# A change to a kernel

A Trainium2 kernel in raw Bass. Each change is traced through the code before it is run; then its result is given, and at the end why.

## The inputs

From the reference program:

~~~python
kernel_name = 'mk_adaln_d1_jaxref_r2_f5b9ad'
~~~

The reference program's inputs, by name, type and shape:

~~~text
L0_attn_x: float32 [2, 4096, 512]
L0_attn_win_f: float32 [2048, 512]
L0_attn_wconv_f: float32 [1024, 1, 4]
L0_attn_bconv_f: float32 [1024]
L0_attn_wx_f: float32 [64, 1024]
L0_attn_wdt_f: float32 [1024, 32]
L0_attn_bdt_f: float32 [1024]
L0_attn_Alog_f: float32 [1024, 16]
L0_attn_Dp_f: float32 [1024]
L0_attn_wout_f: float32 [512, 1024]
L0_attn_win_b: float32 [2048, 512]
L0_attn_wconv_b: float32 [1024, 1, 4]
L0_attn_bconv_b: float32 [1024]
L0_attn_wx_b: float32 [64, 1024]
L0_attn_wdt_b: float32 [1024, 32]
L0_attn_bdt_b: float32 [1024]
L0_attn_Alog_b: float32 [1024, 16]
L0_attn_Dp_b: float32 [1024]
L0_attn_wout_b: float32 [512, 1024]
L0_attn_wproj: float32 [512, 1024]
L0_attn_bproj: float32 [512]
L0_ffn_weight: float32 [512, 512]
L0_ffn_bias: float32 [512]
L0_c: float32 [2, 512]
L0_wmod: float32 [512, 3072]
~~~

## The kernel

This version passes the check below. Parts that the changes do not touch are left out, as marked.

~~~python
import concourse.bass as bass
from concourse import mybir
from contextlib import ExitStack
ACT = mybir.ActivationFunctionType
ALU = mybir.AluOpType
AX = mybir.AxisListType
EXP_LN = "natural_log_exp_and_others"
f32 = mybir.dt.float32
u32 = mybir.dt.uint32
f8 = mybir.dt.float8e4
P = 128
D = 512
DI = 1024
N = 16
TAPS = 4
RANK = 32
L = 4096
NB = 2
ROWS = NB * L
T = 512
TT = T // P
KD = D // P
MT = DI // P
NQ = N // 2
POS = MT * NQ
CH_DIR = ROWS // T
CHUNKS = 2 * CH_DIR
CH_SEQ = L // T
HALO = TAPS - 1
W_U = T + HALO
BLK = 32
NBLK = D // BLK
FP6_MAX = 7.5
EPS = 1e-5
GRID = 64.0
TURNED = (1, 5, 9)
ASIDE = (3, 7, 11)
LATE = 3
SIDE = tuple(sorted(TURNED + ASIDE))
STRAIGHT = [n for n in range(N) if n not in SIDE]
NS, NA, NT = len(STRAIGHT), len(ASIDE), len(TURNED)
JOINS = {n: min(n // 2 + LATE, NQ - 1) for n in ASIDE}
HC, HR, HV = 4, 2, 2
AHEAD = 4
GROUP = 32
NG = P // GROUP
assert MT * NS % HC == 0 and MT * NA % HR == 0 and MT * NT % HV == 0
GENERAL = [
# ... lines 49 to 58 left out
OWN_BANK = 2
PER_TILE = [(f"Y{(j - 1) % MT}", (j * NQ,), OWN_BANK) for j in range(MT)]
PER_TILE += [(f"T{j * N + n}", (j * NQ + n // 2 + 1,), OWN_BANK) for j in range(MT) for n in TURNED]
FIRST = {kind: k for k, kind in enumerate("YDZT")}
SCHEDULE = sorted(GENERAL + PER_TILE, key=lambda entry: (entry[1][0], FIRST.get(entry[0][0], len(FIRST))))
EV = len(SCHEDULE)
AT = {name: at for name, at, bank in SCHEDULE}
BANK = {name: bank for name, at, bank in SCHEDULE}
BY_END = [name for name, at, bank in sorted(SCHEDULE, key=lambda entry: entry[1][-1])]
NUM = {name: e for e, name in enumerate(BY_END)}
LAST = {}
# ... lines 70 to 72 left out
MIDWAY = ("Z", "T")
TAKE = {name: at[-1] + (2 if name[0] in MIDWAY + ("U",) else 1) for name, at, bank in SCHEDULE}
assert all(TAKE[name] <= POS - 1 for name in TAKE)
BY_ACT = [name for name in sorted(AT, key=lambda name: (TAKE[name], name[0] not in MIDWAY, NUM[name])) if name[0] != "Y"]
EVA = len(BY_ACT)
NUM_ACT = {name: e for e, name in enumerate(BY_ACT)}
PROLOGUE = (["H0", "H1", "H2", "H3", "U0", "U1", "U2", "C0", "U3", "C1", "U4", "C2", "U5", "C3", "U6", "C4", "U7", "C5",
             "C6", "C7", "X", "K", "D0", "H0'", "H1'", "H2'", "H3'"])
PRO = len(PROLOGUE)
PRO_NUM = {name: e for e, name in enumerate(PROLOGUE)}
assert all(LAST[name][0][0] != "Y" for name in LAST if LAST[name][1])
RING = 2
STATS_POS = 44
C_SCALE, C_SHIFT, C_KEEP, C_KEEP_PREV, MODC = 0, KD, 2 * KD, 2 * KD + 1, 2 * KD + 2
def setup_stage(nc, io, dram):
    with ExitStack() as ctx:
        sb = lambda name, shape, dt=f32: ctx.enter_context(nc.sbuf_tensor(name, shape, dt))
        sem = lambda name: ctx.enter_context(nc.semaphore(name))
# ... lines 91 to 104 left out
        pp = ctx.enter_context(nc.psum_tensor("su_ps", [P, 4, D], f32))
        pm = ctx.enter_context(nc.psum_tensor("su_pm", [P, 3 * KD, NB], f32))
# ... lines 107 to 142 left out
        def _(pool):
# ... lines 144 to 154 left out
            for d in range(2):
                pool.tensor_tensor(wtap[:, d], stack[:].unsqueeze(1).broadcast_to([P, MT * NG, GROUP]),
                                   taps[:, d].unsqueeze(2).broadcast_to([P, MT * NG, GROUP]),
                                   ALU.mult).then_inc(wtap_made, 1)
        @block.scalar
        def _(act):
# ... lines 161 to 193 left out
        def _(dve):
# ... lines 195 to 202 left out
            dve.wait_ge(mod_cols, 1)
            nc.vector.tensor_scalar(size[:], size[:], 0.25, None, ALU.max).then_inc(mod_cols, 1)
            dve.wait_ge(mod_cols, 2)
            by_column = lambda ap: ap.rearrange("p k b -> p b k")
            nc.vector.scalar_tensor_tensor(gain[:, :, 0, :], by_column(sign[:]), -1.0, by_column(size[:]), ALU.add,
                                           ALU.mult).then_inc(mod_cols, 1)
            dve.wait_ge(mod_cols, 3)
            nc.vector.tensor_tensor(gain[:, :, 1, :], gain[:, :, 0, :], bproj[:].unsqueeze(1).broadcast_to([P, NB, KD]),
                                    ALU.mult).then_inc(mod_cols, 1)
            dve.wait_ge(mod_cols, 4)
            for lo, hi, b in ((0, CH_SEQ, 0), (CH_SEQ, 3 * CH_SEQ, 1), (3 * CH_SEQ, CHUNKS + 2, 0)):
# ... lines 214 to 234 left out
def scan_stage(nc, io, dram):
    with ExitStack() as ctx:
        sb = lambda name, shape, dt=f32: ctx.enter_context(nc.sbuf_tensor(name, shape, dt))
        ps = lambda name, shape: ctx.enter_context(nc.psum_tensor(name, shape, f32))
        sem = lambda name: ctx.enter_context(nc.semaphore(name))
# ... lines 240 to 263 left out
        CT = sb("CT", [P, 2, TT, N])
# ... lines 265 to 302 left out
        IN_PLACE = [n for n in STRAIGHT if n % 2]
# ... lines 304 to 306 left out
            def load_x(rows, row0):
                for tt in range(TT):
                    sp.dma_start(xin[:, tt, :], io[rows][bass.ds(row0 + tt * P, P), :]).then_inc(x_loaded, 16)
            def load_wu(d, m):
                sp.dma_start(win_u[:, m % RING].rearrange("p k c -> p (k c)"), io["win"][d, m]).then_inc(wu_loaded[m % RING], 16)
            def load_wt(d, m):
                sp.dma_start(wtap[:, m % RING].rearrange("p j c -> p (j c)"),
                             dram["wtap"][d, m]).then_inc(wt_loaded[m % RING], 16)
            def store_pre(par, m):
                sp.dma_start(dram["pre"][par, m][:, HALO:], pre[:, m % 2, :]).then_inc(pre_stored[m % 2], 16)
            def load_tapped(par, m, place=tapped, there=tapped_loaded):
                rows = dram["pre"][par, m].rearrange("(j c) w -> c j w", c=GROUP)
                for k in range(TAPS):
                    sp.dma_start(place[k * GROUP:(k + 1) * GROUP, :, :], rows[:, :, k:k + T]).then_inc(there, 16)
            def store_hist(par):
                sp.dma_start(dram["pre"][par].rearrange("m p w -> p m w")[:, :, 0:HALO], hist[:]).then_inc(hist_stored, 16)
            def load_comb(d, half):
                sp.dma_start(comb[:, half * TT:(half + 1) * TT, :],
                             dram["comb"][d][:, half * TT * D:(half + 1) * TT * D]).then_inc(comb_loaded[half], 16)
            def load_z(d, j):
                sp.dma_start(win_z[:, j % 2].rearrange("p k c -> p (k c)"), io["win"][d, MT + j]).then_inc(wz_loaded[j % 2], 16)
                sp.dma_start(skip[:, j % 2], dram["skip"][d, j]).then_inc(sk_loaded[j % 2], 16)
            def load_steps(d):
                sp.dma_start(wdt[:], io["wdtT"][d]).then_inc(wdt_loaded, 16)
                sp.dma_start(bdt[:], io["bdt"][:, d, :]).then_inc(wdt_loaded, 16)
# ... lines 332 to 496 left out
        def _(pool):
# ... lines 498 to 512 left out
            def steps(g, m, s, made):
                pool.wait_ge(dl_ln, g + 1)
                pool.tensor_tensor(delta[:, m % 2, :], sp_a[:], sp_r[:], ALU.add).then_inc(delta_made, 1)
                pool.wait_ge(delta_made, g + 1)
                if m == 0:
                    pool.wait_ge(u_made, made)
                pool.tensor_tensor(du[:, m % 2, :], delta[:, m % 2, :], u[:, s, m, :], ALU.mult).then_inc(du_made, 1)
            def finish_u(c, s, m):
                pool.wait_ge(su_sig, c * MT + m + 1)
                v = u[:, s, m, :]
                pool.tensor_tensor(v, v, su[:, m % 2], ALU.mult).then_inc(u_made, 1)
            def finish_z(g):
                pool.wait_ge(sz_sig, g + 1 + Z0)
                pool.tensor_tensor(z[:], z[:], sz[:], ALU.mult).then_inc(z_made, 1)
            def row_shift(c):
                pool.wait_ge(ln_rstd, c + 1)
                pool.tensor_tensor(nb[:], mv[:, :, 0], rstd[:], ALU.mult).then_inc(ln_nb, 1)
            row_shift(0)
            for m in range(MT):
# ... lines 532 to 534 left out
            with pool.Fori(0, CHUNKS // 2) as r:
                for s in range(2):
                    i = r * 2 + s
                    for j in range(MT):
                        g = i * MT + j
                        pool.wait_ge(du_made, g + 1)
                        for q in range(NQ):
# ... lines 542 to 545 left out
                            pool.tensor_tensor(dBu[:, q % AHEAD], Bb[:, 2 * q:2 * q + 2, :],
                                               du[:, j % 2, :].unsqueeze(1).broadcast_to([P, 2, T]),
                                               ALU.mult).then_inc(dBu_made, 1)
                            for n in ASIDE:
                                if q == JOINS[n]:
                                    k = (j * NA + ASIDE.index(n)) % HR
                                    pool.wait_ge(side_saved, side(g, n) + 1 + A0)
                                    if j == 0:
                                        pool.wait_ge(C_loaded[n // 2], i * 16 + 16)
                                    pool.tensor_tensor(hR[:, k, :], hR[:, k, :], Cb[:, n, :], ALU.mult).then_inc(hR_made, 1)
                            if q == 1:
                                finish_z(g - 1)
# ... lines 558 to 569 left out
        def _(act):
            def take_step(made, bank, g, m):
                act.wait_ge(bg_ready, made)
                if not isinstance(g, int) or g > 0:
                    act.wait_ge(delta_made, g)
                act.activation(sp_r[:], bank[:], ACT.Relu, bias=bdt[:, m:m + 1])
                act.activation(sp_a[:], bank[:], ACT.Abs, bias=bdt[:, m:m + 1]).then_inc(bg_free, 1)
            def step_exp(taken):
                act.wait_ge(bg_free, taken)
                act.activation(sp_a[:], sp_a[:], ACT.Exp, scale=-1.0).then_inc(dl_exp, 1)
            def step_ln(g):
                act.wait_ge(dl_exp, g + 1)
                act.activation(sp_a[:], sp_a[:], ACT.Ln, bias=1.0).then_inc(dl_ln, 1)
            def take_hT(made, bank, k, slot, table):
                act.wait_ge(bg_ready, made)
                act.activation(hT[:, slot, k, :], bank[:], ACT.Identity, scale=table[:, C_SCALE + k:C_SCALE + k + 1],
                               bias=table[:, C_SHIFT + k:C_SHIFT + k + 1]).then_inc(bg_free, 1)
            def take_u(made, bank, c, m, stored):
                act.wait_ge(bg_ready, made)
                if m < 2 and not isinstance(c, int):
                    act.wait_ge(out_stored[m], c * 32 + O0)
                act.wait_ge(hist_stored, stored)
                if not isinstance(c, int) or m >= 2:
                    act.wait_ge(pre_stored[m % 2], c * 64 + (m // 2) * 16)
                act.mul(hist[:, m, :], bank[:, T - HALO:T], cur[:, C_KEEP:C_KEEP + 1]).then_inc(hist_made, 1)
                act.copy(pre[:, m % 2, :], bank[:]).then_inc(bg_free, 1)
            def take_conv(made, bank, m, s):
                act.wait_ge(bg_ready, made)
                act.activation(u[:, s, m, :], bank[:], ACT.Identity, bias=bconv[:, m:m + 1]).then_inc(bg_free, 1)
            def u_exp(taken, c, m, s):
                act.wait_ge(bg_free, taken)
                if m >= 2 or not isinstance(c, int) or c > 0:
                    act.wait_ge(u_made, c * MT + m - 1)
                act.activation(su[:, m % 2], u[:, s, m, :], ACT.Exp, scale=-1.0).then_inc(su_exp, 1)
            def u_ln(c, m):
                act.wait_ge(su_exp, c * MT + m + 1)
                act.activation(su[:, m % 2], su[:, m % 2], ACT.Ln, bias=1.0).then_inc(su_ln, 1)
            def u_sigmoid(c, m):
                act.wait_ge(su_ln, c * MT + m + 1)
                act.activation(su[:, m % 2], su[:, m % 2], ACT.Exp, scale=-1.0).then_inc(su_sig, 1)
            def take_z(made, bank, g):
                act.wait_ge(bg_ready, made)
                act.wait_ge(gated, g + 1)
                act.copy(z[:], bank[:])
                act.activation(sz[:], bank[:], ACT.Exp, scale=-1.0).then_inc(bg_free, 1)
            def z_ln(taken, g):
                act.wait_ge(bg_free, taken)
                act.activation(sz[:], sz[:], ACT.Ln, bias=1.0).then_inc(sz_ln, 1)
            def z_sigmoid(g):
                act.wait_ge(sz_ln, g + 1)
                act.activation(sz[:], sz[:], ACT.Exp, scale=-1.0).then_inc(sz_sig, 1)
            def take_dbc(made, bank):
                act.wait_ge(bg_ready, made)
                act.copy(dbc[0:RANK + 2 * N, :], bank[0:RANK + 2 * N, :]).then_inc(bg_free, 1)
            def take_CT(made, bank, slot):
                act.wait_ge(bg_ready, made)
                rows = bank[:].rearrange("p (t n) -> p t n", t=TT)
                act.copy(CT[:, slot], rows[:, :, RANK + N:RANK + 2 * N]).then_inc(bg_free, 1)
            def take_turned(made, bank, n, s):
                act.wait_ge(bg_ready, made)
                for tt in range(TT):
                    ins = act.mul(turned[:, TURNED.index(n), tt * P:(tt + 1) * P], bank[:, tt * P:(tt + 1) * P],
                                  CT[:, s, tt, n:n + 1])
                ins.then_inc(bg_free, 1)
            def take_out(made, bank, c, tt, stored):
                act.wait_ge(bg_ready, made)
                act.wait_ge(out_stored[tt % 2], stored)
                if tt < 2:
                    act.wait_ge(pre_stored[tt], c * 64 + 64)
                act.activation(outev[:, tt % 2, :], bank[:], ACT.Identity, scale=gain[:, tt:tt + 1],
                               bias=gain[:, KD + tt:KD + tt + 1]).then_inc(bg_free, 1)
            def take_yT(g, last_read):
                act.wait_ge(hC_used, straight(g + 1, 0))
                act.wait_ge(bg_ready, last_read)
                act.copy(yt[:], yT[:]).then_inc(yT_taken, 1)
            def rstd_log(c):
                act.wait_ge(ln_stats, c + 1)
                act.activation(rstd[:], mv[:, :, 1], ACT.Ln, bias=eps[:, 0:1]).then_inc(ln_log, 1)
            def rstd_exp(c):
                act.wait_ge(ln_log, c + 1)
                act.activation(rstd[:], rstd[:], ACT.Exp, scale=-0.5).then_inc(ln_rstd, 1)
            def rstd_negate(c):
                act.wait_ge(ln_rstd, c + 1)
                act.mul(minus_rstd[:], rstd[:], -1.0).then_inc(ln_neg, 1)
            def normalize(c, tt):
                act.wait_ge(ln_nb, c + 1)
                act.wait_ge(ln_neg, c + 1)
                act.activation(xin[:, tt, :], xin[:, tt, :], ACT.Identity, scale=minus_rstd[:, tt:tt + 1],
                               bias=nb[:, tt:tt + 1]).then_inc(ln_done, 1)
            def step_dA(g, j, s, n):
                if n >= 3:
                    act.wait_ge(h_made, g * N + (n - 3) + 1 + H0)
                else:
                    before = [k for k in (N - 3, N - 2, N - 1)
                              if dA_bank(*((s, j - 1) if j else (1 - s, MT - 1)), k) == dA_bank(s, j, n)][0]
                    if before in IN_PLACE:
                        act.wait_ge(hC_made, straight(g - 1, before + 1))
                    else:
                        act.wait_ge(h_made, g * N - N + before + 1 + H0)
                act.activation(dA[dA_bank(s, j, n)][:], delta[:, j % 2, :], ACT.Exp,
                               scale=A[:, s, j * N + n:j * N + n + 1]).then_inc(dA_made, 1)
            nc.scalar.preload_act_table_set(EXP_LN)
            act.wait_ge(consts_made, 2)
# ... lines 673 to 793 left out
        def _(pe):
            def bank_free(i, name):
                before, earlier = LAST[name]
                c = i - 1 if earlier else i
                if before[0] == "Y":
                    pe.wait_ge(gated, c * MT + (int(before[1:]) + 2 if before != "Y7" else 1))
                else:
                    pe.wait_ge(bg_free, freed(c, before))
            def bank_free_before(e):
                if e >= 2:
                    pe.wait_ge(bg_free, e - 1)
            def transpose_x(bank, k, c):
                pe.wait_ge(ln_done, c * TT + TT)
                for tt in range(TT):
                    ins = nc.tensor.matmul(bank[:, tt * P:(tt + 1) * P], xin[:, tt, k * P:(k + 1) * P], ident[:],
                                           start=True, stop=True, is_transpose=True, skip_group_check=True)
                ins.then_inc(bg_ready, 1)
            def project_u(bank, c, m, slot, ks):
                per = len(range(m % RING, MT, RING))
                pe.wait_ge(wu_loaded[m % RING], (c * per + m // RING + 1) * 16)
                if m == 0 and not isinstance(c, int):
                    pe.wait_ge(bg_free, freed(c - 2, "H3"))
                for k in ks:
                    ins = nc.tensor.matmul(bank[:], win_u[:, m % RING, k, :], hT[:, slot, k, :],
                                           start=(k == 0), stop=(k == KD - 1))
                if ks[-1] == KD - 1:
                    ins.then_inc(bg_ready, 1)
            def convolve(bank, c, m):
                per = len(range(m % RING, MT, RING))
                pe.wait_ge(wt_loaded[m % RING], (c * per + m // RING + 1) * 16)
                place = tapped
                if isinstance(c, int) and c == 0:
# ... lines 826 to 833 left out
            def project_z(bank, j, slot, loads, ks):
                pe.wait_ge(wz_loaded[j % 2], loads)
                for k in ks:
                    ins = nc.tensor.matmul(bank[:], win_z[:, j % 2, k, :], hT[:, slot, k, :],
                                           start=(k == 0), stop=(k == KD - 1))
                if ks[-1] == KD - 1:
                    ins.then_inc(bg_ready, 1)
            def project_dbc(bank, c, s, ms):
                pe.wait_ge(wx_loaded, c * 16 + 16)
                pe.wait_ge(u_made, c * MT + ms[-1] + 1)
                for m in ms:
                    ins = nc.tensor.matmul(bank[0:RANK + 2 * N, :], wx[:, m, :], u[:, s, m, :],
                                           start=(m == 0), stop=(m == MT - 1))
                if ms[-1] == MT - 1:
                    ins.then_inc(bg_ready, 1)
            def transpose_C(bank):
                for tt in range(TT):
                    ins = nc.tensor.matmul(bank[:, tt * P:(tt + 1) * P], dbc[:, tt * P:(tt + 1) * P], ident[:],
                                           start=True, stop=True, is_transpose=True, skip_group_check=True)
                ins.then_inc(bg_ready, 1)
            def transpose_state(bank, g, j, n):
                pe.wait_ge(h_made, g * N + n + 1 + H0)
                for tt in range(TT):
                    ins = nc.tensor.matmul(bank[:, tt * P:(tt + 1) * P], hV[:, (j * NT + TURNED.index(n)) % HV, tt * P:(tt + 1) * P],
                                           ident[:], start=True, stop=True, is_transpose=True, skip_group_check=True)
                ins.then_inc(bg_ready, 1)
            def project_step(bank, m):
                nc.tensor.matmul(bank[:], wdt[:, m * P:(m + 1) * P], dbc[0:RANK, :],
                                 start=True, stop=True).then_inc(bg_ready, 1)
            def project_out(bank, c, tt, s, ks):
                for k in ks:
                    m = (k + TT) % MT
                    if tt == 0 and k % TT == 0:
                        pe.wait_ge(comb_loaded[m // TT], c * 16 + 16)
                    if tt == 0 and k == 0:
                        pe.wait_ge(gated, c * MT + 1)
                    ins = nc.tensor.matmul(bank[:], comb[:, m, tt * P:(tt + 1) * P], u[:, s, m, :],
                                           start=(k == 0), stop=(k == MT - 1))
                if ks[-1] == MT - 1:
                    ins.then_inc(bg_ready, 1)
            def add_state(product, first):
                for tt in range(TT):
                    ins = nc.tensor.matmul(yT[:, tt * P:(tt + 1) * P], product[:, tt * P:(tt + 1) * P], ident[:],
                                           start=first and tt == 0, stop=False, is_transpose=True, skip_group_check=True)
                return ins
# ... lines 879 to 973 left out
        def _(dve):
            def row_stats(c):
                dve.wait_ge(x_loaded, c * (16 * TT) + 16 * TT)
                if not isinstance(c, int) or c > 0:
                    dve.wait_ge(ln_nb, c)
                for tt in range(TT):
                    ins = nc.vector.bn_stats(stats[:, tt, :], xin[:, tt, :])
                ins.then_inc(ln_bn, 1)
                dve.wait_ge(ln_bn, c + 1)
                nc.vector.memset(pad[:], 0.0)
                for tt in range(TT):
                    ins = nc.vector.bn_aggr(mv[:, tt, :], stats[:, tt, :])
                ins.then_inc(ln_stats, 1)
            def gate(made, bank, g, m, s):
                dve.wait_ge(bg_ready, made)
                dve.wait_ge(z_made, g + 1 + Z0)
                nc.vector.tensor_tensor(u[:, s, m, :], bank[:], z[:], ALU.mult).then_inc(gated, 1)
            def h_free(g, n):
                before = [k for k in STRAIGHT if k < n and k not in IN_PLACE]
                dve.wait_ge(hC_made, straight(g, before[-1] + 1) if before
                            else straight(g - 1, [k for k in STRAIGHT if k not in IN_PLACE][-1] + 1))
# ... lines 995 to 998 left out
            with dve.Fori(0, CHUNKS // 2) as r:
                for s in range(2):
                    i = r * 2 + s
                    for j in range(MT):
                        g = i * MT + j
                        dve.wait_ge(state_kept, g - 6 + K0)
                        for q in range(NQ):
# ... lines 1006 to 1008 left out
                            for k in range(2):
# ... lines 1010 to 1026 left out
                                nc.vector.tensor_tensor_scan(to, dA[dA_bank(s, j, n)][:], dBu[:, q % AHEAD, k, :],
                                                             state[:, c:c + 1], ALU.mult, ALU.add).then_inc(h_made, 1)
                            if q == 1:
                                name = f"Y{(j - 1) % MT}"
                                gate(ready(i, name), bg[OWN_BANK], g - 1, (j - 1) % MT, s if j else 1 - s)
                            own = 2 if 2 * q + 1 in STRAIGHT else 1
                            for k in range(own):
# ... lines 1034 to 1042 left out
                                nc.vector.tensor_tensor(hC[:, (j * NS + STRAIGHT.index(n)) % HC, :], bank[:],
                                                        Cb[:, n, :], ALU.mult).then_inc(hC_made, 1)
                                if k == 0:
                                    dve.wait_ge(h_made, g * N + n + 2 + H0)
# ... lines 1047 to 1060 left out
def final_stage(nc, io, dram, out):
    PAIRS = ROWS // (2 * P)
    HALF = PAIRS // NB
    SLOTS = 4
    with ExitStack() as ctx:
        sb = lambda name, shape, dt=f32: ctx.enter_context(nc.sbuf_tensor(name, shape, dt))
        ps = lambda name, shape: ctx.enter_context(nc.psum_tensor(name, shape, f32))
        sem = lambda name: ctx.enter_context(nc.semaphore(name))
# ... lines 1069 to 1071 left out
        SC, SH, GB, GBB = range(4)
        tab, tmp = sb("f_tab", [P, NB, 4, D]), sb("f_tmp", [P, 2, D])
        wq, wT = sb("f_wq", [P, KD, D]), sb("f_wT", [P, NB, KD, D])
        xr, pf, pb = (sb("f_x", [P, SLOTS, 2, D]), sb("f_pf", [P, SLOTS, KD, 2 * P]), sb("f_pb", [P, SLOTS, KD, 2 * P]))
        turned = sb("f_turned", [P, 2, KD, 2 * P])
        x1, nrm = sb("f_x1", [P, SLOTS, 2, D]), sb("f_nrm", [P, 2, 2, D])
        stats, mv = sb("f_st", [P, 2, 6]), sb("f_mv", [P, 2, 2])
        rstd, minus_rstd, nb = sb("f_rstd", [P, 2]), sb("f_minus_rstd", [P, 2]), sb("f_nb", [P, 2])
        amax, scale, rscale = sb("f_amax", [P, 4 * NBLK]), sb("f_scale", [P, 2, 4 * NBLK]), sb("f_rscale", [P, 4 * NBLK])
        ratio, grid = sb("f_ratio", [P, 4 * D]), sb("f_grid", [P, 4 * D], f8)
        xd, xdT = sb("f_xd", [P, 2, 2, D]), sb("f_xdT", [P, 2, KD, P])
        res = sb("f_res", [P, 2, 2, D])
        eps, below, pad = sb("f_eps", [P, 1]), sb("f_below", [P, 1]), sb("f_pad", [P, 1])
        step_of, least = sb("f_step_of", [P, 1]), sb("f_least", [P, 1])
        spare, act_spare = sb("f_spare", [P, 1]), sb("f_act_spare", [P, 1])
        pt, po, both = ps("f_pt", [P, 2, D]), ps("f_po", [P, 2, 2, D]), ps("f_both", [P, 2, D])
        consts_made, small, wmod_loaded, w_in = sem("f_consts"), sem("f_small"), sem("f_wmodl"), sem("f_win")
        silu_made, cB_made, mod_mm, mod_taken = sem("f_silu"), sem("f_cB_made"), sem("f_mod_mm"), sem("f_mod_taken")
        dstep, tab_made, wq_made = sem("f_dstep"), sem("f_tab_made"), sem("f_wq_made")
        w_ratio, w_grid = sem("f_w_ratio"), sem("f_w_grid")
        wT_mm, wT_made = sem("f_wT_mm"), sem("f_wT_made")
        loaded = [sem(f"f_loaded{k}") for k in range(SLOTS)]
        turned_made, both_made, bias_added, x1_made = sem("f_turned_made"), sem("f_both_made"), sem("f_bias_added"), sem("f_x1_made")
        bn_made, stats_made, log_made, rstd_made = sem("f_bn"), sem("f_stats"), sem("f_log"), sem("f_rstd_made")
        negated, nb_made, nrm_made, scaled, h_made = (sem("f_negated"), sem("f_nb_made"), sem("f_nrm_made"),
                                                      sem("f_scaled"), sem("f_h_made"))
        amax_made, scale_made, rscale_made, ratio_made = (sem("f_amax_made"), sem("f_scale_made"), sem("f_rscale_made"),
                                                          sem("f_ratio_made"))
        grid_made, xd_made, xdT_mm, xdT_made = sem("f_grid_made"), sem("f_xd_made"), sem("f_xdT_mm"), sem("f_xdT_made")
        step_made = sem("f_step_made")
        ffn_mm, res_made = sem("f_ffn_mm"), sem("f_res_made")
        stored = [sem("f_stored0"), sem("f_stored1")]
        block = ctx.enter_context(nc.Block())
        def over_pairs(engine, step):
            for lo, hi in ((4, HALF - 4), (HALF, PAIRS - 4)):
                for r in range(lo - 4, lo):
                    step(r, r % 4, None)
                with engine.Fori(0, (hi - lo) // 4) as q:
                    for a in range(4):
                        step(q * 4 + (lo + a), a, lo // HALF)
            for r in range(PAIRS - 4, PAIRS):
                step(r, r % 4, None)
        batch_of = lambda r, batch: batch if batch is not None else r // HALF
        exists = lambda r: not isinstance(r, int) or 0 <= r < PAIRS
        loads_to = lambda r, a: r * 12 + (48 - 12 * (a % SLOTS))
        stores_to = lambda r, a: r * 8 + (16 - 8 * (a % 2))
        blocks = lambda ap: ap.rearrange("p (b c) -> p b c", c=BLK)
        per_block = lambda ap, n: ap.unsqueeze(2).broadcast_to([P, n, BLK])
        def wait_past(engine, semaphore, value):
            if not isinstance(value, int) or value > 0:
                engine.wait_ge(semaphore, value)
        @block.sync
        def _(sp):
# ... lines 1125 to 1128 left out
            def share(direction, g):
                first = (1 + direction * CH_DIR + g // 2) * KD
                cols = slice(g % 2 * 2 * P, (g % 2 + 1) * 2 * P)
                return dram["part"][first:first + KD, :, cols].rearrange("k p t -> p k t")
            def load(r):
                wait_past(sp, x1_made, r - SLOTS + 1)
                s = r % SLOTS
                sp.dma_start(pf[:, s], share(0, r)).then_inc(loaded[s], 16)
                sp.dma_start(pb[:, s], share(1, PAIRS - 1 - r)).then_inc(loaded[s], 16)
                sp.dma_start(xr[:, s], tiles(io["x"][r * (2 * P):(r + 1) * (2 * P), :])).then_inc(loaded[s], 16)
            def store(r):
                sp.wait_ge(res_made, r + 1)
                sp.dma_start(tiles(out[r * (2 * P):(r + 1) * (2 * P), :]), res[:, r % 2]).then_inc(stored[r % 2], 16)
            load(0)
            sp.dma_start(wmod[:], io["wmod"][:, 3 * D:6 * D].rearrange("(k p) n -> p k n", p=P)).then_inc(wmod_loaded, 16)
            for r in range(1, 4):
                load(r)
            for r in range(PAIRS):
# ... lines 1147 to 1154 left out
        def _(pool):
            pool.memset(ident[:], 0.0).then_inc(consts_made, 1)
            pool.wait_ge(consts_made, 1)
            pool.affine_select(out=ident[:], in_=ident[:], compare_op=ALU.not_equal, fill=1.0, base=0,
                               pattern=[[-1, P]], channel_multiplier=1)
            pool.memset(below[:], -2.0 ** -27)
            pool.memset(step_of[:], GRID / FP6_MAX)
            pool.memset(least[:], GRID * 1e-30)
            pool.memset(eps[:], EPS).then_inc(consts_made, 1)
            pool.wait_ge(tab_made, 1)
            by_row = lambda b, a: tab[:, b, a, :].unsqueeze(1).broadcast_to([P, 2, D])
            def modulate(r, a, b):
                pool.wait_ge(nrm_made, r + 1)
                pool.tensor_tensor(nrm[:, a % 2], nrm[:, a % 2], by_row(b, SC), ALU.mult).then_inc(scaled, 1)
                pool.wait_ge(scaled, r + 1)
                pool.tensor_tensor(nrm[:, a % 2], nrm[:, a % 2], by_row(b, SH), ALU.add).then_inc(h_made, 1)
            def add_bias(r, a, b):
                pool.wait_ge(nrm_made, r + 1)
                x = x1[:, a % SLOTS]
                pool.tensor_tensor(x, x, by_row(b, GBB), ALU.add).then_inc(bias_added, 1)
            def step(r, a, batch):
                pool.wait_ge(grid_made, r + 1)
                wait_past(pool, xdT_mm, 2 * r - 2)
                pool.tensor_tensor(spare[:], eps[:], eps[:], ALU.add)
                pool.tensor_tensor(blocks(xd[:, a % 2].rearrange("p t n -> p (t n)")), blocks(grid[:, 0:2 * D]),
                                   per_block(scale[:, a % 2, 0:2 * NBLK], 2 * NBLK), ALU.mult).then_inc(xd_made, 1)
                if exists(r + 1):
                    add_bias(r + 1, a + 1, batch_of(r + 1, batch))
                if exists(r + 2):
                    modulate(r + 2, a + 2, batch_of(r + 2, batch))
# ... lines 1185 to 1190 left out
        def _(act):
# ... lines 1192 to 1202 left out
            def normalize(r, a):
                act.wait_ge(stats_made, r + 1)
                wait_past(act, nrm_made, r)
                act.activation(rstd[:], mv[:, :, 1], ACT.Ln, bias=eps[:, 0:1]).then_inc(log_made, 1)
                act.wait_ge(log_made, r + 1)
                act.activation(rstd[:], rstd[:], ACT.Exp, scale=-0.5).then_inc(rstd_made, 1)
                act.wait_ge(rstd_made, r + 1)
                act.mul(minus_rstd[:], rstd[:], -1.0).then_inc(negated, 1)
                act.wait_ge(negated, r + 1)
                for t in range(2):
                    ins = act.mul(nb[:, t:t + 1], mv[:, t, 0:1], minus_rstd[:, t:t + 1])
                ins.then_inc(nb_made, 1)
                act.wait_ge(nb_made, r + 1)
                wait_past(act, ratio_made, r - 1)
                for t in range(2):
                    ins = act.activation(nrm[:, a % 2, t, :], x1[:, a % SLOTS, t, :], ACT.Identity, scale=rstd[:, t:t + 1],
                                         bias=nb[:, t:t + 1])
                ins.then_inc(nrm_made, 1)
            def turn(r, a):
                s = a % SLOTS
                act.wait_ge(loaded[s], loads_to(r, a))
                wait_past(act, both_made, r - 1)
                act.copy(turned[:, a % 2], pb[:, s, :, ::-1]).then_inc(turned_made, 1)
            def step(r, a, batch):
# ... lines 1227 to 1232 left out
                act.copy(act_spare[:], eps[:])
                act.activation(grid[:, 0:2 * D], ratio[:, 0:2 * D], ACT.Identity, bias=below[:, 0:1], saturate=False).then_inc(grid_made, 1)
                if exists(r + 2):
                    normalize(r + 2, a + 2)
                for t in range(2):
                    act.wait_ge(xdT_mm, 2 * r + (t + 1))
                    wait_past(act, ffn_mm, r)
                    act.copy(xdT[:, t].rearrange("p k c -> p (k c)"), pt[:, t, :]).then_inc(xdT_made, 1)
            for r in range(3):
                turn(r, r)
            normalize(0, 0)
            normalize(1, 1)
            over_pairs(act, step)
        @block.tensor
        def _(pe):
            pe.wait_ge(consts_made, 2)
            def add_shares(r, a):
                s = a % SLOTS
                pe.wait_ge(loaded[s], loads_to(r, a))
                pe.wait_ge(turned_made, r + 1)
                wait_past(pe, x1_made, r)
                for t in range(2):
                    for k in range(KD):
                        nc.tensor.matmul(both[:, t, k * P:(k + 1) * P], pf[:, s, k, t * P:(t + 1) * P], ident[:],
                                         start=(k == 0), stop=False, is_transpose=True, skip_group_check=True)
                    for k in range(KD):
                        ins = nc.tensor.matmul(both[:, t, k * P:(k + 1) * P], turned[:, a % 2, k, t * P:(t + 1) * P], ident[:],
                                               start=False, stop=(k == KD - 1), is_transpose=True, skip_group_check=True)
                ins.then_inc(both_made, 1)
# ... lines 1262 to 1276 left out
            for k in range(KD):
                if k >= 2:
                    pe.wait_ge(wT_made, k - 1)
                for o in range(KD):
                    ins = nc.tensor.matmul(pt[:, k % 2, o * P:(o + 1) * P], wq[:, o, k * P:(k + 1) * P], ident[:],
                                           start=True, stop=True, is_transpose=True, skip_group_check=True)
                ins.then_inc(wT_mm, 1)
            pe.wait_ge(wT_made, KD)
            def step(r, a, batch):
# ... lines 1286 to 1289 left out
                for t in range(2):
                    wait_past(pe, xdT_made, 2 * r)
                    for k in range(KD):
                        ins = nc.tensor.matmul(pt[:, t, k * P:(k + 1) * P], xd[:, a % 2, t, k * P:(k + 1) * P], ident[:],
                                               start=True, stop=True, is_transpose=True, skip_group_check=True)
                    ins.then_inc(xdT_mm, 1)
                wait_past(pe, res_made, r - 1)
                for t in range(2):
                    pe.wait_ge(xdT_made, 2 * r + (t + 1))
                    for k in range(KD):
                        ins = nc.tensor.matmul(po[:, a % 2, t, :], xdT[:, t, k, :], wT[:, b, k, :],
                                               start=(k == 0), stop=(k == KD - 1))
                ins.then_inc(ffn_mm, 1)
            add_shares(2, 2)
            over_pairs(pe, step)
        @block.vector
        def _(dve):
            steps_done = [0]
            def then_wait(ins):
                steps_done[0] += 1
                ins.then_inc(dstep, 1)
                dve.wait_ge(dstep, steps_done[0])
            dve.wait_ge(consts_made, 2)
            dve.wait_ge(w_in, 16)
            wflat, nw = wq[:].rearrange("p k n -> p (k n)"), KD * NBLK
            wscale = scale[:].rearrange("p a n -> p (a n)")[:, 0:nw]
            then_wait(nc.vector.tensor_reduce(amax[:, 0:nw], blocks(wflat), AX.X, ALU.max, apply_absolute_value=True))
            then_wait(nc.vector.tensor_scalar(wscale, amax[:, 0:nw], GRID / FP6_MAX, GRID * 1e-30, ALU.mult, ALU.max))
            then_wait(nc.vector.reciprocal(rscale[:, 0:nw], wscale))
            nc.vector.tensor_tensor(blocks(ratio[:]), blocks(wflat), per_block(rscale[:, 0:nw], nw), ALU.mult).then_inc(w_ratio, 1)
            dve.wait_ge(w_grid, 1)
            nc.vector.tensor_tensor(blocks(wflat), blocks(grid[:]), per_block(wscale, nw), ALU.mult).then_inc(wq_made, 1)
            def residual(r, a):
                s = a % SLOTS
                dve.wait_ge(loaded[s], loads_to(r, a))
                wait_past(dve, res_made, r - 3)
                dve.wait_ge(both_made, r + 1)
                nc.vector.tensor_tensor(x1[:, s], both[:], xr[:, s], ALU.add).then_inc(x1_made, 1)
                dve.wait_ge(x1_made, r + 1)
                wait_past(dve, stats_made, r)
                for t in range(2):
                    ins = nc.vector.bn_stats(stats[:, t, :], x1[:, s, t, :])
                ins.then_inc(bn_made, 1)
                dve.wait_ge(bn_made, r + 1)
                wait_past(dve, nb_made, r)
                nc.vector.memset(pad[:], 0.0)
                for t in range(2):
                    ins = nc.vector.bn_aggr(mv[:, t, :], stats[:, t, :])
                ins.then_inc(stats_made, 1)
# ... lines 1339 to 1341 left out
            for b in range(NB):
                for a, slot in enumerate((SH, SC, GB)):
                    dve.wait_ge(mod_mm, b * 3 + a + 1)
                    raw = pt[:, (b * 3 + a) % 2, :]
                    if slot == GB:
                        then_wait(nc.vector.tensor_scalar(tmp[:, 0, :], raw, 0.0, 2.0, ALU.is_ge, ALU.mult))
                        then_wait(nc.vector.tensor_scalar(tmp[:, 1, :].bitcast(u32), raw.bitcast(u32), 0x7FFFFFFF, None,
                                                          ALU.bitwise_and))
                        then_wait(nc.vector.tensor_scalar(tmp[:, 1, :], tmp[:, 1, :], 0.25, None, ALU.max))
                        ins = nc.vector.scalar_tensor_tensor(tab[:, b, slot, :], tmp[:, 0, :], -1.0, tmp[:, 1, :],
                                                             ALU.add, ALU.mult)
                        ins.then_inc(mod_taken, 1)
                        dve.wait_ge(mod_taken, b * 3 + a + 1)
                        then_wait(nc.vector.tensor_tensor(tab[:, b, slot + 1, :], tab[:, b, slot, :], row[:],
                                                          ALU.mult))
                    elif slot == SC:
                        nc.vector.tensor_scalar_add(tab[:, b, slot, :], raw, 1.0).then_inc(mod_taken, 1)
# ... lines 1359 to 1362 left out
            for k in range(KD):
                dve.wait_ge(wT_mm, k + 1)
                for b in range(NB):
                    ins = nc.vector.tensor_tensor(wT[:, b, k, :], pt[:, k % 2, :], tab[:, b, GB, :], ALU.mult)
                ins.then_inc(wT_made, 1)
            def finish(r, a, stores):
                dve.wait_ge(ffn_mm, r + 1)
                dve.wait_ge(bias_added, r + 1)
                wait_past(dve, stored[a % 2], stores)
                nc.vector.tensor_tensor(res[:, a % 2], po[:, a % 2], x1[:, a % SLOTS], ALU.add).then_inc(res_made, 1)
            def divide(r, a):
                src, n = nrm[:, a % 2].rearrange("p t n -> p (t n)"), 2 * NBLK
                dve.wait_ge(h_made, r + 1)
                nc.vector.tensor_reduce(amax[:, 0:n], blocks(src), AX.X, ALU.max,
                                        apply_absolute_value=True).then_inc(amax_made, 1)
                dve.wait_ge(amax_made, r + 1)
                wait_past(dve, xd_made, r - 1)
                own = scale[:, a % 2, 0:n]
                nc.vector.tensor_tensor(amax[:, 0:n], amax[:, 0:n], step_of[:].broadcast_to([P, n]),
                                        ALU.mult).then_inc(step_made, 1)
                dve.wait_ge(step_made, r + 1)
                nc.vector.tensor_tensor(own, amax[:, 0:n], least[:].broadcast_to([P, n]), ALU.max).then_inc(scale_made, 1)
                dve.wait_ge(scale_made, r + 1)
                nc.vector.reciprocal(rscale[:, 0:n], own).then_inc(rscale_made, 1)
                dve.wait_ge(rscale_made, r + 1)
                wait_past(dve, grid_made, r)
                nc.vector.tensor_tensor(blocks(ratio[:, 0:2 * D]), blocks(src), per_block(rscale[:, 0:n], n),
                                        ALU.mult).then_inc(ratio_made, 1)
            def step(r, a, batch):
                divide(r, a)
                if exists(r + 2):
                    residual(r + 2, a + 2)
                if exists(r - 1):
                    finish(r - 1, a + 3, stores_to(r - 3, a - 3))
            over_pairs(dve, step)
            finish(PAIRS - 1, PAIRS - 1, stores_to(PAIRS - 3, PAIRS - 1))
def program(nc, io, out):
    dram = {
        "comb": nc.dram_tensor("comb_scratch", (2, P, MT * D), f32).ap(),
        "wtap": nc.dram_tensor("wtap_scratch", (2, MT, P, NG * GROUP), f32).ap(),
        "pre": nc.dram_tensor("pre_scratch", (2, MT, P, W_U), f32).ap(),
        "skip": nc.dram_tensor("skip_scratch", (2, MT, P, P), f32).ap(),
        "modt": nc.dram_tensor("mod_scratch", (P, CHUNKS + 2, MODC), f32).ap(),
        "gain": nc.dram_tensor("gain_scratch", (P, CHUNKS, 2 * KD), f32).ap(),
        "A": nc.dram_tensor("A_scratch", (P, 2, MT * N), f32).ap(),
        "bc": nc.dram_tensor("bc_scratch", (2, 2 * N, T), f32).ap(),
        "part": nc.dram_tensor("part_scratch", ((CHUNKS + 1) * KD, P, T), f32).ap(),
# ... lines 1410 to 1413 left out
def kernel(**inputs):
# ... lines 1415 to 1418 left out
    both = lambda name: [a[f"L0_attn_{name}_f"], a[f"L0_attn_{name}_b"]]
# ... lines 1420 to 1443 left out
    for name, v in layouts.items():
        arrays[f"in_{name}"] = np.ascontiguousarray(v)
        io[name] = nc.dram_tensor(f"in_{name}", v.shape, mybir.dt.from_np(v.dtype), kind="ExternalInput").ap()
    out = nc.dram_tensor("out_rows", (ROWS, D), f32, kind="ExternalOutput").ap()
# ... lines 1448 to 1451 left out
~~~

## The check

Each version is built for the chip and then run in the instruction-level simulator with its race detector on. The run must end, and the outputs must be finite and agree with the reference within bounds. A version can fail by a data race, a semaphore race, a deadlock, NaN or inf, wrong values, a read of memory that it has not written, or a refusal by the build. The simulator fills memory that was never written with NaN and refuses most reads of bytes that still belong to an earlier tile.

## Change 1, to the kernel above

~~~diff
--- before.py
+++ after.py
@@ -1077,14 +1077,15 @@
         x1, nrm = sb("f_x1", [P, SLOTS, 2, D]), sb("f_nrm", [P, 2, 2, D])
         stats, mv = sb("f_st", [P, 2, 6]), sb("f_mv", [P, 2, 2])
         rstd, minus_rstd, nb = sb("f_rstd", [P, 2]), sb("f_minus_rstd", [P, 2]), sb("f_nb", [P, 2])
-        amax, scale, rscale = sb("f_amax", [P, 4 * NBLK]), sb("f_scale", [P, 2, 4 * NBLK]), sb("f_rscale", [P, 4 * NBLK])
+        scale = sb("f_scale", [P, 2, 4 * NBLK])
         ratio, grid = sb("f_ratio", [P, 4 * D]), sb("f_grid", [P, 4 * D], f8)
         xd, xdT = sb("f_xd", [P, 2, 2, D]), sb("f_xdT", [P, 2, KD, P])
         res = sb("f_res", [P, 2, 2, D])
         eps, below, pad = sb("f_eps", [P, 1]), sb("f_below", [P, 1]), sb("f_pad", [P, 1])
-        step_of, least = sb("f_step_of", [P, 1]), sb("f_least", [P, 1])
         spare, act_spare = sb("f_spare", [P, 1]), sb("f_act_spare", [P, 1])
-        pt, po, both = ps("f_pt", [P, 2, D]), ps("f_po", [P, 2, 2, D]), ps("f_both", [P, 2, D])
+        pt, po, both = ps("f_pt", [P, 2, D]), ps("f_po", [P, 2, D]), ps("f_both", [P, 2, D])
+        per = ps("f_per", [P, 3, 4 * NBLK])
+        amax, own, rscale = per[:, 0, :], per[:, 1, :], per[:, 2, :]
         consts_made, small, wmod_loaded, w_in = sem("f_consts"), sem("f_small"), sem("f_wmodl"), sem("f_win")
         silu_made, cB_made, mod_mm, mod_taken = sem("f_silu"), sem("f_cB_made"), sem("f_mod_mm"), sem("f_mod_taken")
         dstep, tab_made, wq_made = sem("f_dstep"), sem("f_tab_made"), sem("f_wq_made")
@@ -1098,7 +1099,7 @@
         amax_made, scale_made, rscale_made, ratio_made = (sem("f_amax_made"), sem("f_scale_made"), sem("f_rscale_made"),
                                                           sem("f_ratio_made"))
         grid_made, xd_made, xdT_mm, xdT_made = sem("f_grid_made"), sem("f_xd_made"), sem("f_xdT_mm"), sem("f_xdT_made")
-        step_made = sem("f_step_made")
+        own_made = sem("f_own_made")
         ffn_mm, res_made = sem("f_ffn_mm"), sem("f_res_made")
         stored = [sem("f_stored0"), sem("f_stored1")]
         block = ctx.enter_context(nc.Block())
@@ -1137,7 +1138,7 @@
                 sp.dma_start(pb[:, s], share(1, PAIRS - 1 - r)).then_inc(loaded[s], 16)
                 sp.dma_start(xr[:, s], tiles(io["x"][r * (2 * P):(r + 1) * (2 * P), :])).then_inc(loaded[s], 16)
             def store(r):
-                sp.wait_ge(res_made, r + 1)
+                sp.wait_ge(res_made, 2 * r + 2)
                 sp.dma_start(tiles(out[r * (2 * P):(r + 1) * (2 * P), :]), res[:, r % 2]).then_inc(stored[r % 2], 16)
             load(0)
             sp.dma_start(wmod[:], io["wmod"][:, 3 * D:6 * D].rearrange("(k p) n -> p k n", p=P)).then_inc(wmod_loaded, 16)
@@ -1158,8 +1159,6 @@
             pool.affine_select(out=ident[:], in_=ident[:], compare_op=ALU.not_equal, fill=1.0, base=0,
                                pattern=[[-1, P]], channel_multiplier=1)
             pool.memset(below[:], -2.0 ** -27)
-            pool.memset(step_of[:], GRID / FP6_MAX)
-            pool.memset(least[:], GRID * 1e-30)
             pool.memset(eps[:], EPS).then_inc(consts_made, 1)
             pool.wait_ge(tab_made, 1)
             by_row = lambda b, a: tab[:, b, a, :].unsqueeze(1).broadcast_to([P, 2, D])
@@ -1236,7 +1235,7 @@
                     normalize(r + 2, a + 2)
                 for t in range(2):
                     act.wait_ge(xdT_mm, 2 * r + (t + 1))
-                    wait_past(act, ffn_mm, r)
+                    wait_past(act, ffn_mm, 2 * r - 1 + t)
                     act.copy(xdT[:, t].rearrange("p k c -> p (k c)"), pt[:, t, :]).then_inc(xdT_made, 1)
             for r in range(3):
                 turn(r, r)
@@ -1293,13 +1292,13 @@
                         ins = nc.tensor.matmul(pt[:, t, k * P:(k + 1) * P], xd[:, a % 2, t, k * P:(k + 1) * P], ident[:],
                                                start=True, stop=True, is_transpose=True, skip_group_check=True)
                     ins.then_inc(xdT_mm, 1)
-                wait_past(pe, res_made, r - 1)
                 for t in range(2):
+                    wait_past(pe, res_made, 2 * r - 1 + t)
                     pe.wait_ge(xdT_made, 2 * r + (t + 1))
                     for k in range(KD):
-                        ins = nc.tensor.matmul(po[:, a % 2, t, :], xdT[:, t, k, :], wT[:, b, k, :],
+                        ins = nc.tensor.matmul(po[:, t, :], xdT[:, t, k, :], wT[:, b, k, :],
                                                start=(k == 0), stop=(k == KD - 1))
-                ins.then_inc(ffn_mm, 1)
+                    ins.then_inc(ffn_mm, 1)
             add_shares(2, 2)
             over_pairs(pe, step)
         @block.vector
@@ -1314,15 +1313,16 @@
             wflat, nw = wq[:].rearrange("p k n -> p (k n)"), KD * NBLK
             wscale = scale[:].rearrange("p a n -> p (a n)")[:, 0:nw]
             then_wait(nc.vector.tensor_reduce(amax[:, 0:nw], blocks(wflat), AX.X, ALU.max, apply_absolute_value=True))
-            then_wait(nc.vector.tensor_scalar(wscale, amax[:, 0:nw], GRID / FP6_MAX, GRID * 1e-30, ALU.mult, ALU.max))
-            then_wait(nc.vector.reciprocal(rscale[:, 0:nw], wscale))
+            nc.vector.tensor_scalar(wscale, amax[:, 0:nw], GRID / FP6_MAX, GRID * 1e-30, ALU.mult, ALU.max)
+            then_wait(nc.vector.tensor_scalar(own[:, 0:nw], amax[:, 0:nw], GRID / FP6_MAX, GRID * 1e-30, ALU.mult, ALU.max))
+            then_wait(nc.vector.reciprocal(rscale[:, 0:nw], own[:, 0:nw]))
             nc.vector.tensor_tensor(blocks(ratio[:]), blocks(wflat), per_block(rscale[:, 0:nw], nw), ALU.mult).then_inc(w_ratio, 1)
             dve.wait_ge(w_grid, 1)
             nc.vector.tensor_tensor(blocks(wflat), blocks(grid[:]), per_block(wscale, nw), ALU.mult).then_inc(wq_made, 1)
             def residual(r, a):
                 s = a % SLOTS
                 dve.wait_ge(loaded[s], loads_to(r, a))
-                wait_past(dve, res_made, r - 3)
+                wait_past(dve, res_made, 2 * r - 6)
                 dve.wait_ge(both_made, r + 1)
                 nc.vector.tensor_tensor(x1[:, s], both[:], xr[:, s], ALU.add).then_inc(x1_made, 1)
                 dve.wait_ge(x1_made, r + 1)
@@ -1366,24 +1366,25 @@
                     ins = nc.vector.tensor_tensor(wT[:, b, k, :], pt[:, k % 2, :], tab[:, b, GB, :], ALU.mult)
                 ins.then_inc(wT_made, 1)
             def finish(r, a, stores):
-                dve.wait_ge(ffn_mm, r + 1)
                 dve.wait_ge(bias_added, r + 1)
                 wait_past(dve, stored[a % 2], stores)
-                nc.vector.tensor_tensor(res[:, a % 2], po[:, a % 2], x1[:, a % SLOTS], ALU.add).then_inc(res_made, 1)
+                for t in range(2):
+                    dve.wait_ge(ffn_mm, 2 * r + (t + 1))
+                    nc.vector.tensor_tensor(res[:, a % 2, t], po[:, t], x1[:, a % SLOTS, t], ALU.add).then_inc(res_made, 1)
             def divide(r, a):
                 src, n = nrm[:, a % 2].rearrange("p t n -> p (t n)"), 2 * NBLK
                 dve.wait_ge(h_made, r + 1)
+                wait_past(dve, scale_made, r)
                 nc.vector.tensor_reduce(amax[:, 0:n], blocks(src), AX.X, ALU.max,
                                         apply_absolute_value=True).then_inc(amax_made, 1)
                 dve.wait_ge(amax_made, r + 1)
+                nc.vector.tensor_scalar(own[:, 0:n], amax[:, 0:n], GRID / FP6_MAX, GRID * 1e-30, ALU.mult,
+                                        ALU.max).then_inc(own_made, 1)
+                dve.wait_ge(own_made, r + 1)
+                nc.vector.reciprocal(rscale[:, 0:n], own[:, 0:n]).then_inc(rscale_made, 1)
                 wait_past(dve, xd_made, r - 1)
-                own = scale[:, a % 2, 0:n]
-                nc.vector.tensor_tensor(amax[:, 0:n], amax[:, 0:n], step_of[:].broadcast_to([P, n]),
-                                        ALU.mult).then_inc(step_made, 1)
-                dve.wait_ge(step_made, r + 1)
-                nc.vector.tensor_tensor(own, amax[:, 0:n], least[:].broadcast_to([P, n]), ALU.max).then_inc(scale_made, 1)
-                dve.wait_ge(scale_made, r + 1)
-                nc.vector.reciprocal(rscale[:, 0:n], own).then_inc(rscale_made, 1)
+                nc.vector.tensor_scalar(scale[:, a % 2, 0:n], amax[:, 0:n], GRID / FP6_MAX, GRID * 1e-30, ALU.mult,
+                                        ALU.max).then_inc(scale_made, 1)
                 dve.wait_ge(rscale_made, r + 1)
                 wait_past(dve, grid_made, r)
                 nc.vector.tensor_tensor(blocks(ratio[:, 0:2 * D]), blocks(src), per_block(rscale[:, 0:n], n),
~~~

### Trace

1. The hunks, in order.
- Declarations: `amax`, `rscale`, `step_of` and `least` leave SBUF. `po` goes from `[P, 2, 2, D]` to `[P, 2, D]`. A PSUM tensor `per` `[P, 3, 64]` carries `amax`, `own` and `rscale`.
- Semaphores: `step_made` becomes `own_made`.
- Sync `store`: waits `res_made` at `2 * r + 2`.
- Pool: two memsets go.
- Act: the `xdT` copy waits `ffn_mm` at `2 * r - 1 + t`.
- PE: the `res_made` wait and the `ffn_mm` increment move inside the `t` loop, and `po[:, t, :]` is the output.
- DVE weight setup: `wscale` and `own` are made by two `tensor_scalar`.
- DVE `residual`: waits `2 * r - 6`.
- DVE `finish`: two adds, one per `t`.
- DVE `divide`: `amax`, `own`, `rscale`, then `scale`, then `ratio`.

2. PSUM space. `pt` takes 2*512*4 = 4096 bytes (two banks), and `po` and `both` take the same. `per` takes 3*64*4 = 768 bytes. The sum is 13056 of 16384 bytes; the three large tensors fill six whole banks, so `per` begins in the seventh. Every printed user of `amax`, `own` and `rscale` is a DVE instruction, so no second engine is seen in that bank. SBUF shrinks.

3. Legality of the PSUM operands. `tensor_reduce` writes fp32 to PSUM from SBUF. Both `tensor_scalar` forms read one PSUM tensor. `reciprocal` reads and writes PSUM with one input. The `ratio` multiply takes `src` or `wflat` from SBUF and `rscale` from PSUM. The Trainium skill's page "PSUM — Partial Sum Buffer" permits one PSUM tensor input per VectorE instruction and 4-byte writes; every case fits. The old `amax` by `step_of` two-tensor form is gone. In `finish`, `po[:, t]` is the only PSUM input. GpSimd reads `scale`, still in SBUF.

4. Names and slices. `nw` = 4*16 = 64 fits `[P, 64]`, and `n` = 32 fits too. `divide` no longer assigns a local `own`, so the name resolves to `per[:, 1, :]`. `res[:, a % 2, t]`, `po[:, t]` and `x1[:, a % SLOTS, t]` are all `[P, 512]`; the two adds cover the former `[P, 2, 512]`.

5. Weight setup. `amax` is reduced and waited on through `then_wait`. The `wscale` instruction carries no increment; is it complete before `wq` is multiplied by it? Two later DVE instructions with `then_wait` follow it, then `ratio` and the wait on `w_grid`. VectorE is strict FIFO, and a later DVE completion is waited on before the read. Waiting on only the last instruction of a run is also how `bn_stats` feeds `bn_aggr`. `own` is waited on before `reciprocal`, and `rscale` before `ratio`. `wscale` and `own` have equal formulas, so divisor and multiplier agree.

6. `divide`, first trip r = 0. `wait_past(dve, scale_made, 0)` emits nothing. `amax` was last read in weight setup, past several DVE waits. `amax_made` >= 1 guards the read into `own`, `own_made` >= 1 guards `reciprocal`, and `rscale_made` >= 1 guards `ratio`. `scale[:, 0]` overwrites weight scales whose last reader signals `wq_made`; many awaited DVE instructions (the `tab` builds) lie between.

7. `divide`, middle trip r = 6. Is `amax` overwritten while the `scale` instruction of r = 5 still reads it? `scale_made` >= 6 counts the trips 0 to 5, so it has finished. `own` is rewritten after its reader, `reciprocal` of r = 5, was awaited by `rscale_made` >= 6. `rscale` is rewritten after `ratio` of r = 5: `amax_made` >= 7 belongs to a later DVE instruction and is awaited first. In the last trips, where `residual` no longer runs, that same wait remains.

8. Does Pool see `scale` of the right pair? It reads after `grid_made` >= r + 1. The act wait ahead of `grid` is in left-out lines of `step`; that pairing existed before. On DVE, `scale` is now issued before `ratio` on the FIFO engine, so an order through `ratio_made` includes it, just as `wT_made` covers its two products. Overwriting slot `a % 2` waits on `xd_made` >= r - 1, exactly the pairs 0 to r - 2.

9. `ffn_mm` now counts two per pair. For pair r and half t it reaches 2r + t + 1. `finish` waits `2 * r + (t + 1)`: exact. Act overwrites `xdT[:, t]` after the matmuls of pair r - 1, half t, whose value is 2(r - 1) + t + 1 = 2r - 1 + t: exact. At r = 0 the values are -1 and 0 and are skipped; at r = 1 they are 1 and 2. Fori trips begin at r = 4, giving 7 and 8.

10. `res_made` also counts two per pair. PE reuses `po[:, t]` after value 2(r - 1) + t + 1 = 2r - 1 + t, as written. While DVE reads half 1 of the old pair, PE may write half 0 of the new one: each half is 2048 bytes, a bank of its own. The store needs both adds: 2r + 2. `residual(r)` reuses `x1` of r - 4, finished at 2(r - 4) + 2 = 2r - 6. At r = 2 and 3 nothing is waited for, which suits four fresh slots. All increments come from one engine each.

11. Could the single `po` buffer close a cycle? At r = 5, PE matmuls need `res_made` >= 9 and 10, made by `finish(4)` in DVE `step(5)`. `finish(4)` needs `ffn_mm` 9 and 10 from PE `step(4)`. Before it DVE runs `divide(5)`, whose `h_made` >= 6 comes from Pool `step(3)`, and `residual(7)`, whose `res_made` >= 8 is `finish(3)` from DVE `step(4)`. `both_made` >= 8 comes from `add_shares(7)`; with `add_shares(2, 2)` issued ahead, the count implies one set three pairs ahead per step. Its printed wait for DVE, `x1_made` >= 7, is met by `residual(6)` of DVE `step(4)`. The PE step's call is in left-out lines, but nothing printed points backward.

12. Act at r = 5: `normalize(7)` needs `stats_made` >= 8, from `residual(7)`, which comes before `finish(4)`. The copies need `xdT_mm` 11 and 12, whose transposes precede the PE result wait, and `ffn_mm` 9 and 10 from PE `step(4)`. The dependence goes back a pair, so it drains. The last `finish(PAIRS - 1, ...)` needs `ffn_mm` of 2*PAIRS, met by the last PE step, whose own wait of 2*PAIRS - 2 is met by `finish(PAIRS - 2)`.

13. Removed constants. `step_of` and `least` have no remaining printed reader; the immediates `GRID / FP6_MAX` and `GRID * 1e-30` give the same multiply then max. The wait on `consts_made` stays at 2. Left-out lines of `step` could hold an old count, yet the printed waits on `ffn_mm` and `res_made` are all rescaled.

14. Weighing. No fault follows from the printed lines. The riskiest new access is PE writing `po[:, t, :]` with only one pair of buffers; `wait_past(pe, res_made, 2 * r - 1 + t)` closes it. The second is the rewrite of `amax`, closed by `wait_past(dve, scale_made, r)`. The forecast is that the version will pass, with a small remainder for the left-out lines.

Verdict before the run: it passes the check (chance of passing: 88 in 100).

### Result

The version passed the check. It also gave the right result on a Trainium2 chip.

## Why change 1 passed

A near version failed with a data race:

~~~text
RaceCondition: Single-core race (core 0)
WRITE(f_per) without proper synchronization with prior op READ(f_per) which is DVE instruction #11791, but this WRITE is only synchronized with DVE instructions through #11790.
Prior Instruction I-17507 : DVE TensorScalarPtr wait:S[f_xd_made]>=29 out=[dt.float32@f_scale_set:[[128, 128], [1, 32]]] in=[dt.float32@f_per_set:[[192, 128], [1, 32]], 8.533333333333333, 0.000000000000000000000000000064] op0=AluOpType.mult reverse0=False op1=AluOpType.max reverse1=False apply_transpose=False is_tensor_scalar_addr=False is_scalar_tensor_tensor=False is_tensor_tensor_scan=False negate_second_output=False  update:S[f_scale_made]++1
[cut]
~~~

From that version to this one:

~~~diff
--- before.py
+++ after.py
@@ -1375,4 +1375,5 @@
                 src, n = nrm[:, a % 2].rearrange("p t n -> p (t n)"), 2 * NBLK
                 dve.wait_ge(h_made, r + 1)
+                wait_past(dve, scale_made, r)
                 nc.vector.tensor_reduce(amax[:, 0:n], blocks(src), AX.X, ALU.max,
                                         apply_absolute_value=True).then_inc(amax_made, 1)
~~~

The easiest break is `amax` in `divide`. It now has two readers: the `own` multiply, awaited through `own_made`, and the later `tensor_scalar` into `scale[:, a % 2, 0:n]`, which the rest of the same `divide` never awaits. `wait_past(dve, scale_made, r)` ahead of `tensor_reduce` holds the next write until that second read has completed.

The near version lacks only this line. Its message names the read: a DVE op with `wait:S[f_xd_made]>=29` and `update:S[f_scale_made]++1`. The wait is at r - 1, so r = 30. The write is likely the `tensor_reduce` into `amax` of r = 31. It is synchronized only through #11790, likely the `reciprocal` awaited by `rscale_made`, and the read is #11791.

Up to r = 29, `residual(r + 2, a + 2)` runs between two `divide` calls and awaits later DVE completions such as `x1_made`. PAIRS is 8192 / 256 = 32, so `exists(32)` is false at r = 30, and `finish` awaits no DVE completion late enough to cover the read.

The deciding rule comes from the message: a DVE write over bytes that an earlier DVE instruction reads needs a wait or an explicit drain that covers that read. In the starting kernel, `amax` was last read by the op that raised `scale_made`, and `dve.wait_ge(scale_made, r + 1)` awaited it in the same trip.

The trace in hindsight. The forecast was right. Step 7 decided it: it asked whether `amax` is overwritten while the `scale` instruction still reads it, and closed that with `scale_made`. It tried r = 6, where `residual` also covers the read; the trip that needs the line alone is r = 31.

The recounts hold: 13056 bytes, `ffn_mm` 9 and 10 at r = 5, `res_made` 8 for `residual(7)`, and 62 for the last PE wait. Steps 8, 11 and 13 leaned on left-out lines of `step`. The pass settles for the simulator that these hold no stale count and that the single `po` buffer closes no cycle; the chip run also gave the right result.

To carry over. When a change gives a reused buffer a second, later reader on the same engine, check that a wait or an explicit drain covers that reader before the next write, above all in the last trips, where a conditional call such as `residual` and its waits drop out.
